# A change to a kernel

A Trainium2 kernel in raw Bass. Each change is traced through the code before it is run; then its result is given, and at the end why.

## The inputs

From the reference program:

~~~python
kernel_name = 'mk_cond_seq_d4_seqx_r4_98c09a'
~~~

The reference program's inputs, by name, type and shape:

~~~text
x: float32 [2, 1024, 256]
cond_1024: float32 [2, 256]
L0_cond_attention_weights: float32 [256, 16]
L0_cond_temperature: float32 [1, 1, 16]
L0_cond_values: float32 [256, 16, 64]
L0_cond_operator: float32 [1024, 256]
L0_cond_ff1: float32 [512, 256]
L0_cond_ff1_bias: float32 [1, 1, 256]
L0_cond_ff2: float32 [256, 256]
L0_cond_ff2_bias: float32 [1, 1, 256]
L0_cond_ln_gamma: float32 [256]
L0_cond_ln_beta: float32 [256]
L1_cond_norm1_w: float32 [256]
L1_cond_film1_w: float32 [256, 512]
L1_cond_film1_b: float32 [512]
L1_cond_q_w: float32 [256, 256]
L1_cond_q_b: float32 [256]
L1_cond_k_w: float32 [256, 256]
L1_cond_k_b: float32 [256]
L1_cond_v_w: float32 [256, 256]
L1_cond_v_b: float32 [256]
L1_cond_proj_w: float32 [256, 256]
L1_cond_proj_b: float32 [256]
L1_cond_norm2_w: float32 [256]
L1_cond_film2_w: float32 [256, 512]
L1_cond_film2_b: float32 [512]
L1_cond_mlp_w1: float32 [256, 1024]
L1_cond_mlp_b1: float32 [1024]
L1_cond_mlp_w2: float32 [1024, 256]
L1_cond_mlp_b2: float32 [256]
L2_cond_ln_g: float32 [256]
L2_cond_ln_b: float32 [256]
L2_cond_Wg: float32 [256, 256]
L2_cond_bg: float32 [256]
L2_cond_Wb: float32 [256, 256]
L2_cond_bb: float32 [256]
L2_cond_Wqkv: float32 [768, 256]
L2_cond_bqkv: float32 [768]
L2_cond_Wp: float32 [256, 256]
L2_cond_bp: float32 [256]
L2_cond_W1: float32 [1024, 256]
L2_cond_b1: float32 [1024]
L2_cond_W2: float32 [256, 1024]
L2_cond_b2: float32 [256]
L3_cond_W_ada: float32 [256, 256]
L3_cond_b_ada: float32 [256]
L3_cond_ln1_g: float32 [256]
L3_cond_ln1_b: float32 [256]
L3_cond_Wqkv: float32 [3072, 256]
L3_cond_qn_g: float32 [64]
L3_cond_qn_b: float32 [64]
L3_cond_kn_g: float32 [64]
L3_cond_kn_b: float32 [64]
L3_cond_Wout: float32 [256, 1024]
L3_cond_mlp_g: float32 [256]
L3_cond_mlp_b: float32 [256]
L3_cond_Wgate: float32 [8, 256]
L3_cond_fc1s: float32 [8, 1024, 256]
L3_cond_b1s: float32 [8, 1024]
L3_cond_fc2s: float32 [8, 256, 1024]
L3_cond_b2s: float32 [8, 256]
~~~

## The kernel

This version passes the check below. Parts that the changes do not touch are left out, as marked.

~~~python
from contextlib import ExitStack
import concourse.bass as bass
from concourse import mybir
F32 = mybir.dt.float32
BF16 = mybir.dt.bfloat16
F32R = mybir.dt.float32r
U32 = mybir.dt.uint32
ALU = mybir.AluOpType
ACT = mybir.ActivationFunctionType
AX = mybir.AxisListType
P = 128
B, S, D = 2, 1024, 256
T = B * S // P
TB = S // P
KF = D // P
C = 512
NC = B * S // C
TC = C // P
H = 16
# ... lines 20 to 23 left out
    def sem(self, name):
        self.held.append(self.nc.alloc_semaphore(name=name))
        return self.held[-1]
# ... lines 27 to 32 left out
class Stage:
    def __init__(self, nc, sems, name):
        self.nc, self.sems, self.name, self.ctx = nc, sems, name, ExitStack()
# ... lines 36 to 40 left out
    def sb(self, name, shape, dt=F32):
        return self.ctx.enter_context(self.nc.sbuf_tensor(f"{self.name}_{name}", shape, dt))
    def ps(self, name, shape=(P, C), dt=F32):
        return self.ctx.enter_context(self.nc.psum_tensor(f"{self.name}_{name}", list(shape), dt))
    def sem(self, name):
        return self.sems.sem(f"{self.name}_{name}")
# ... lines 47 to 49 left out
    with Stage(nc, sems, "load") as s:
        banks = [s.ps(f"turned{i}") for i in range(8)]
        loaded = [s.sem(f"loaded{c}") for c in range(NC)]
# ... lines 53 to 89 left out
        self.raw = s.sb("film_raw", [P, 2, M, B])
        self.loaded, self.summed, self.read, self.made = (s.sem(f"film_{n}") for n in ("loaded", "summed", "read", "made"))
    def sp_load(self, sp):
        w = self.w
        for kf in range(KF):
# ... lines 95 to 109 left out
        g, fb, nw, raw = self.g, self.fb, self.nw, self.raw
# ... lines 111 to 123 left out
class LaterGains:
    HD = 64
# ... lines 126 to 135 left out
        self.loaded, self.kept, self.spread, self.silus, self.cols, self.rows, self.step_, self.read = (
            s.sem(f"later_{n}") for n in ("loaded", "kept", "spread", "silu", "col_sums", "row_sums", "step", "read"))
# ... lines 138 to 140 left out
        for t_, src in ((self.wgT, w2["WgT"]), (self.wbT, w2["WbT"]), (self.waT, w3["WadaT"])):
            sp.dma_start(t_[:, :, :], src.rearrange("(k p) n -> p k n", p=P)).then_inc(self.loaded, 16)
        for t_, src in ((self.lg, w2["lng"]), (self.lb, w2["lnb"]), (self.bg, w2["bg"]), (self.bb, w2["bb"]),
                        (self.ba, w3["bada"]), (self.l1b, w3["l1b"]), (self.l1g, w3["l1g"])):
            sp.dma_start(t_[:, :], columns(src), allow_slow_non_contiguous=True).then_inc(self.loaded, 16)
        for t_, src in ((self.rlg, w2["lng"]), (self.rlb, w2["lnb"]), (self.rbg, w2["bg"]), (self.rbb, w2["bb"])):
# ... lines 147 to 151 left out
        for t_, src in ((g["mlpg"], w3["mlpg"]), (g["mlpb"], w3["mlpb"])):
            sp.dma_start(t_[:, :], columns(src), allow_slow_non_contiguous=True).then_inc(self.kept, 16)
        sp.wait_ge(self.kept, 16 * 2)
    def wait_loaded(self, eng):
        eng.wait_ge(self.loaded, 16 * (3 + 7 + 4 + 8))
# ... lines 157 to 182 left out
    def step(self, dve, ins):
        self.steps += 1
        ins.then_inc(self.step_, 1)
        dve.wait_ge(self.step_, self.steps)
# ... lines 187 to 220 left out
class CentredWeights:
    HD = 64
    NQ = 3 * H * 64
    def __init__(self, s, g, w):
        self.g, self.w = g, w
        self.raw = s.sb("centre_raw", [P, self.NQ])
        self.tree, self.mean = s.sb("centre_tree", [P, 2 * H, self.HD // 2]), s.sb("centre_mean", [P, 2 * H])
        self.sums = 0
        self.loaded, self.kept, self.totals, self.means, self.centred, self.rounded, self.rest = (
            s.sem(f"centre_{n}") for n in ("loaded", "kept", "totals", "means", "centred", "rounded", "rest"))
# ... lines 231 to 245 left out
        src, n = qk, self.HD // 2
# ... lines 247 to 269 left out
        val = [s.sb(f"val_{n}", [P, KF, H * 64], F32R) for n in ("hi", "lo")]
        op = [s.sb(f"op_{n}", [P, FT, D], F32R) for n in ("hi", "lo")]
        ff1 = s.sb("ff1", [P, 2 * KF, D])
        ff1o = [s.sb(f"ff1o_{n}", [P, KF, D], F32R) for n in ("hi", "lo")]
# ... lines 274 to 276 left out
        b1 = s.sb("b1", [P, KF])
        b2, gam, bet = s.sb("b2", [P, D]), s.sb("gam", [P, D]), s.sb("bet", [P, D])
        csum = s.sb("csum", [P, KF, B * S])
        cp = [s.sb(f"csum_{n}", [P, KF, C], F32R) for n in ("hi", "lo")]
# ... lines 281 to 288 left out
        ap = [s.sb(f"aT_{n}", [P, 3, C], F32R) for n in ("hi", "lo")]
        oT = s.sb("oT", [P, KF, C])
        oTp = [s.sb(f"oT_{n}", [P, KF, C], F32R) for n in ("hi", "lo")]
# ... lines 292 to 295 left out
        res = s.sb("res", [P, T, D])
        val32 = res[:, 0:TB, :].rearrange("p t n -> p (t n)").rearrange("p (k n) -> p k n", k=KF)
        op32 = res[:, TB:T, :]
        bank = [s.ps(f"bank{i}") for i in range(8)]
# ... lines 300 to 534 left out
            def step(ins):
                n_ch[0] += 1
                ins.then_inc(ch, 1)
                dve.wait_ge(ch, n_ch[0])
# ... lines 539 to 559 left out
            def rows(c, i):
                w_ = C // PIECES
                cc = slice(c * C + i * w_, c * C + (i + 1) * w_)
                dve.wait_ge(dens, 2 * (c + 1))
                dc = slice(i * w_, (i + 1) * w_)
                step(dve.reciprocal(den[:, c % 2, dc], den[:, c % 2, dc]))
                step(dve.tensor_tensor(att[:, cc], att[:, cc], den[:, c % 2, dc], ALU.mult))
                if i < PIECES - 1:
                    step(dve.tensor_copy(rhl[0:H, c % 2, dc], att[:, cc]))
                else:
                    dve.tensor_copy(rhl[0:H, c % 2, dc], att[:, cc]).then_inc(attr, 1)
# ... lines 571 to 631 left out
        self.xn = s.sb(f"{name}_xn", [P, 2 * TC, D])
# ... lines 633 to 636 left out
    def step(self, dve, ins):
        self.steps += 1
        ins.then_inc(self.chain, 1)
        dve.wait_ge(self.chain, self.steps)
# ... lines 641 to 677 left out
        for kf in range(KF):
# ... lines 679 to 684 left out
        for kf in range(KF):
# ... lines 686 to 708 left out
def rows(ap):
    n = ap.shape[-1]
    return ap.rearrange("(a n) -> a n", a=1).broadcast_to([P, n])
def columns(ap):
    return ap.rearrange("(k p) -> p k", p=P)
def layer1_qkv(nc, sems, g, w, w2):
    with Stage(nc, sems, "l1qkv") as s:
# ... lines 716 to 720 left out
        bank = [s.ps(f"bank{i}") for i in range(8)]
        nt = NormTurn(s, g["X"], g["gain"][:, 0], g["shift"][:, 0], g["ident"], bank[0:2], 1e-6, mean=False)
        kept, loaded, scaled, qks, qkc, vs, vc, qkh, qkl, vh, vl = (s.sem(n) for n in (
            "l2_weights", "loaded", "bias_scaled", "qk_sum", "qk_copied", "v_sum", "v_copied", "qk_hi", "qk_lo", "v_hi", "v_lo"))
# ... lines 725 to 742 left out
        def _(act):
# ... lines 744 to 747 left out
            def qk(c):
                for n, (bias, sc) in enumerate(((bqs, SC), (bk, 1.0))):
                    for m in range(KF):
# ... lines 751 to 753 left out
                        act.activation(full[:, n * KF + m, :], bank[2 + n * KF + m][:, :], ACT.Identity,
                                       bias=bias[:, m:m + 1], scale=sc).then_inc(qkc, 1)
# ... lines 756 to 817 left out
def layer1_attention(nc, sems, g, w):
    with Stage(nc, sems, "l1att") as s:
# ... lines 820 to 822 left out
        pT = [s.sb(f"pT_{n}", [P, 2, TB, C], F32R) for n in ("hi", "lo")]
# ... lines 824 to 828 left out
        (loaded, xbs, scores, maxes, exps, filled, his, emptied, outs, outc, inverse) = (s.sem(n) for n in (
            "loaded", "bias_added", "scores", "maxes", "exps", "ring_filled", "turned_hi", "ring_emptied", "out_sum",
            "out_copied", "inverse"))
        block = s.block()
        def place(part, t, half):
            return pT[part][:, t // TC % 2, half * TC:(half + 1) * TC, (t % TC) * P:(t % TC + 1) * P]
# ... lines 835 to 930 left out
        def _(act):
            def high(t):
# ... lines 933 to 955 left out
def layer1_mlp(nc, sems, g, w):
    F = 4 * D // P
    with Stage(nc, sems, "l1mlp") as s:
        X = g["X"]
        w1, w2 = s.sb("w1", [P, KF, 4 * D]), s.sb("w2", [P, F, D])
        b1, b2 = s.sb("b1", [P, F]), s.sb("b2", [P, D])
        xb = s.sb("xb", [P, T, D])
        y = s.sb("y", [P, 4, C])
        yp = [s.sb(f"y_{n}", [P, 2, F, C], F32R) for n in ("hi", "lo")]
        w1p = [s.sb(f"w1_{n}", [P, KF, 4 * D], F32R) for n in ("hi", "lo")]
        w2p = [s.sb(f"w2_{n}", [P, F, D], F32R) for n in ("hi", "lo")]
        xp = [s.sb(f"x_{n}", [P, 2, KF, C], F32R) for n in ("hi", "lo")]
        bank = [s.ps(f"bank{i}") for i in range(8)]
        nt = NormTurn(s, X, g["gain"][:, 1], g["shift"][:, 1], g["ident"], bank[0:2], 1e-6, mean=False)
        xbs, ups, upc, yhs, yls, downs, downc, whs, wls, xhs, xls = (s.sem(n) for n in (
            "bias_added", "up_sum", "gelu", "gelu_hi", "gelu_lo", "down_sum", "down_added", "weights_hi", "weights_lo",
            "x_hi", "x_lo"))
        wloaded, loaded = [s.sem(f"w{i + 1}_loaded") for i in range(2)], s.sem("biases_loaded")
# ... lines 974 to 999 left out
        def _(act):
            def high(quads):
                for q in quads:
                    src, hi, lo = quarters[q]
# ... lines 1004 to 1023 left out
        def _(pe):
            nt.pe_turn(pe, 0)
            def down(c):
                pe.wait_ge(yls, (c + 1) * F)
                pe.wait_ge(wls, 8)
                if c >= 1:
                    pe.wait_ge(downc, c * TC)
                for t in range(TC):
                    for j in range(F):
                        for i, (a, b) in enumerate(PASSES):
                            mm = pe.matmul(bank[6 + t // 2][:, (t % 2) * D:(t % 2 + 1) * D],
                                           yp[a][:, c % 2, j, t * P:(t + 1) * P], w2p[b][:, j, :],
                                           start=j == 0 and i == 0, stop=j == F - 1 and i == 2)
                    if t % 2:
                        mm.then_inc(downs, 1)
# ... lines 1039 to 1058 left out
        def _(dve):
            nt.dve_start(dve)
            def split(c):
# ... lines 1062 to 1093 left out
class Heads:
# ... lines 1095 to 1109 left out
        self.loaded = [s.sem(f"loaded{i}") for i in range(2)]
        self.vloaded = [s.sem(f"v_loaded{i}") for i in range(2)]
        self.stored = [s.sem(f"stored{i}") for i in range(2)]
# ... lines 1113 to 1120 left out
    def sp_program(self, sp):
        def load(n):
            u = n % 2
            self.need(sp, self.scores, TB * (n - 1))
            for p_ in range(2):
                for c in range(2):
                    r = slice(c * self.hd, (c + 1) * self.hd)
                    sp.dma_start(self.Q[r, u, p_, :].bitcast(F32), self.q[p_, n, :, :]).then_inc(self.loaded[u], 16)
                    sp.dma_start(self.K[r, u, p_, :].bitcast(F32), self.k[p_, n, :, c * C:(c + 1) * C]).then_inc(self.loaded[u], 16)
# ... lines 1130 to 1194 left out
    def empty(self, eng, g, half):
# ... lines 1196 to 1200 left out
        dst = self.pT[:, n % 2, :, at:at + P // 2]
        src = self.ring[half][:, :].rearrange("p (k q) -> p k q", k=TB)
# ... lines 1203 to 1245 left out
class NarrowPairs:
# ... lines 1247 to 1265 left out
        self.loaded = [s.sem(f"loaded{i}") for i in range(self.SLOTS)]
        self.stored = [s.sem(f"stored{i}") for i in range(2)]
# ... lines 1268 to 1280 left out
    def sp_program(self, sp):
        hd = self.hd
        def load(m):
            u = m % self.SLOTS
            self.need(sp, self.scores, 4 * TB * (m - self.SLOTS + 1))
            if m < self.SLOTS:
                sp.wait_ge(self.ones, 2 * (m + 1))
            for h in range(2):
                n, r = 2 * m + h, 64 * h
                sp.dma_start(self.Q[r:r + 2 * hd, u, :].bitcast(F32),
                             self.q[n, :, :, :].rearrange("p d s -> (p d) s")).then_inc(self.loaded[u], 16)
                sp.dma_start(self.K[r + hd:r + 3 * hd, u, :].bitcast(F32),
                             self.k[n, :, :, :].rearrange("p d s -> (p d) s")).then_inc(self.loaded[u], 16)
                sp.dma_start(self.Q[r + 2 * hd:r + 3 * hd, u, :].bitcast(F32), self.q[n, 0, :, :]).then_inc(self.loaded[u], 16)
                sp.dma_start(self.K[r:r + hd, u, :].bitcast(F32), self.k[n, 0, :, :]).then_inc(self.loaded[u], 16)
# ... lines 1296 to 1437 left out
def layer2_qkv(nc, sems, g, w):
    HD = D // H
    with Stage(nc, sems, "l2qkv") as s:
# ... lines 1441 to 1444 left out
        hi, lo = s.sb("hi", [P, 2, 4, C], F32R), s.sb("lo", [P, 2, 4, C], F32R)
        bank = [s.ps(f"bank{i}") for i in range(8)]
        nt = NormTurn(s, X, g["gain2"], g["shift2"], g["ident"], bank[0:2], 1e-5)
        sums, fulls, his, los, stored, vs, vc = (s.sem(n) for n in (
# ... lines 1449 to 1464 left out
        def _(act):
            nt.act_start(act)
            def qk(c):
                for n in range(4):
# ... lines 1469 to 1472 left out
                    act.activation(full[:, c % 2, n, :], bank[2 + n][:, :], ACT.Identity,
                                   bias=bc[:, m, i:i + 1]).then_inc(fulls, 1)
# ... lines 1475 to 1504 left out
        def _(dve):
            nt.dve_start(dve)
            bv = br[:, 2:3 * D:3].rearrange("p (h d) -> p h d", h=H)
            def split(c):
# ... lines 1509 to 1525 left out
def heads_stage(nc, sems, g, name, form, parts, V, out, hd, vscale, w3=None):
# ... lines 1527 to 1552 left out
        bank = [s.ps(f"bank{i}") for i in range(4)]
        loaded = [s.sem(f"loaded{i}") for i in range(2)]
# ... lines 1555 to 1584 left out
def layer2_out(nc, sems, g, out, w):
# ... lines 1586 to 1589 left out
    with Stage(nc, sems, "l2out") as s:
# ... lines 1591 to 1595 left out
        xn = s.sb("xn", [P, T, D])
        bank = [s.ps(f"bank{i}") for i in range(4)]
        loaded, inv_loaded = ([s.sem(f"{n}{i}") for i in range(NC)] for n in ("loaded", "inverses_loaded"))
# ... lines 1599 to 1604 left out
        def _(sp):
# ... lines 1606 to 1608 left out
            def load(c, to, sem, view):
                b, at = c * C // S, c * C % S
                for j in range(J):
                    n0 = b * H + j * HJ
                    sp.dma_start(to[:, c, j, :], view(n0, at)).then_inc(sem[c], 16)
# ... lines 1614 to 1635 left out
        def _(dve):
# ... lines 1637 to 1643 left out
            def finish(c):
                for t in range(c * TC, (c + 1) * TC):
                    dve.wait_ge(normed, t + 1)
                    dve.tensor_tensor(xn[:, t, :], xn[:, t, :], g["rgain2"][:, t // TB, :], ALU.mult).then_inc(gained, 1)
                for t in range(c * TC, (c + 1) * TC):
                    dve.wait_ge(gained, t + 1)
                    dve.wait_ge(shifted, t + 1)
                    dve.tensor_tensor(X[:, t, :], X[:, t, :], xn[:, t, :], ALU.add).then_inc(done, 1)
# ... lines 1652 to 1678 left out
        def _(act):
            for c in range(NC):
# ... lines 1681 to 1684 left out
                for t in range(c * TC, (c + 1) * TC):
                    act.activation(xn[:, t, :], X[:, t, :], ACT.Identity, bias=nmean[:, t:t + 1],
                                   scale=rstd[:, t:t + 1]).then_inc(normed, 1)
        @block.gpsimd
        def _(pool):
            pool.wait_ge(bl, 16)
# ... lines 1691 to 1695 left out
class NormTurnParts(NormTurn):
    def __init__(self, *args, **kw):
        super().__init__(*args, **kw)
        s, name = args[0], kw.get("name", "norm")
        self.parts = [s.sb(f"{name}_{n}", [P, NC, KF, C], F32R) for n in ("hi", "lo")]
        self.written, self.split = s.sem(f"{name}_written"), s.sem(f"{name}_split")
    def act_scale(self, act, c):
        b = c * C // S
        if c >= self.bufs:
            act.wait_ge(self.split, (c - self.bufs + 1) * KF)
        for kf in range(KF):
            act.wait_ge(self.turned, c * KF + kf + 1)
            for to, sem in ((self.out[:, c % self.bufs, kf, :], self.written), (self.parts[0][:, c, kf, :], self.ready)):
                act.activation(to, self.banks[kf][:, :], ACT.Identity, bias=self.shift[:, kf, b:b + 1],
                               scale=self.gain[:, kf, b:b + 1]).then_inc(sem, 1)
    def dve_split(self, dve, c):
        for kf in range(KF):
            dve.wait_ge(self.written, c * KF + kf + 1)
            dve.wait_ge(self.ready, c * KF + kf + 1)
            dve.tensor_tensor(self.parts[1][:, c, kf, :], self.out[:, c % self.bufs, kf, :],
                              self.parts[0][:, c, kf, :].bitcast(F32), ALU.subtract).then_inc(self.split, 1)
    def wait_split(self, eng, c):
        eng.wait_ge(self.split, (c + 1) * KF)
def layer3_qkv(nc, sems, g, w):
    HD, W = 64, H * 64
    LATER = {1: 2, 3: 3}
    with Stage(nc, sems, "l3qkv") as s:
        X, wp, ident = g["X"], (g["w3hi"], g["w3lo"]), g["ident"]
        tb = s.ps("turns", (P, W))
# ... lines 1725 to 1728 left out
        xn = s.sb("xn", [P, 2 * W])
# ... lines 1730 to 1732 left out
        hi, lo = s.sb("hi", [P, 2, W], F32R), s.sb("lo", [P, 2, W], F32R)
# ... lines 1734 to 1736 left out
        stored, vstored = [s.sem(f"stored{i}") for i in range(2)], [s.sem(f"v_stored{i}") for i in range(2)]
        block = s.block()
        @block.sync
        def _(sp):
            for tt in range(T):
# ... lines 1742 to 1744 left out
                for i in range(2):
                    for part, src, made in ((0, hi, his), (1, lo, los)):
                        sp.wait_ge(made, 2 * tt + i + 1)
                        sp.dma_start(g["q3k3"][i][part, b * H:(b + 1) * H, :, at:at + P].rearrange("(j a) d s -> (a d) j s", a=2),
                                     src[:, i, :].bitcast(F32).rearrange("p (j s) -> p j s", j=8)).then_inc(stored[i], 16)
            for i in range(2):
                sp.wait_ge(stored[i], T * 32)
                sp.wait_ge(vstored[i], T // 2 * 16)
        @block.tensor
        def _(pe):
# ... lines 1755 to 1769 left out
            for tt in range(T):
# ... lines 1771 to 1773 left out
                for j in range(6):
                    i, half = divmod(j, 2)
# ... lines 1776 to 1799 left out
        def _(act):
# ... lines 1801 to 1803 left out
            def round_hi(tt, i):
                act.wait_ge(fulls, 2 * tt + i + 1)
                if tt >= 1:
                    act.wait_ge(stored[i], tt * 32)
                act.activation(hi[:, i, :], full[:, i, :], ACT.Copy).then_inc(his, 1)
            for tt in range(T):
# ... lines 1810 to 1813 left out
                for i in range(2):
                    act.wait_ge(sums, tt * 2 + i + 1)
                    act.activation(qk[:, tt % 2, i * W:(i + 1) * W], sumb[i][:, :], ACT.Copy).then_inc(copied, 1)
# ... lines 1817 to 1826 left out
                act.activation(vsb[:, tt % 2, :], sumb[2][:, :], ACT.Copy).then_inc(vc, 1)
# ... lines 1828 to 1836 left out
            def step(ins):
                n[0] += 1
                ins.then_inc(ch, 1)
                dve.wait_ge(ch, n[0])
# ... lines 1841 to 1872 left out
        def _(pool):
            for tt in range(T):
                for i in range(2):
                    if tt >= 1:
                        pool.wait_ge(stored[i], tt * 32)
                    pool.wait_ge(his, 2 * tt + i + 1)
                    pool.tensor_tensor(lo[:, i, :], full[:, i, :], hi[:, i, :].bitcast(F32), ALU.subtract).then_inc(los, 1)
E = 8
CAP = B * S // E
# ... lines 1882 to 1917 stand in the diff
        lb, cb = s.ps("logits"), s.ps("counts")
        y, spare = s.sb("y", [P, F, CAP]), s.sb("spare", [P, 2, KF * 2 * CAP])
        xT = [y[:, :, :].rearrange("p f c -> p (f c)"), spare[:, :, :].rearrange("p a n -> p (a n)")]
        xn = s.sb("xn", [P, T, D])
        st, mv, rstd = s.sb("st", [P, T, 6]), s.sb("mv", [P, T, 2]), s.sb("rstd", [P, T])
        lg = s.sb("lg", [P, T, E])
# ... lines 1924 to 1934 left out
        val = s.sb("val", [P, E, T, VALS], BF16)
        rest = s.sb("rest", [P, E, T])
        oh = s.sb("onehot", [P, OHS, CAP], BF16)
        nmean = s.sb("nmean", [P, T])
        part = s.sb("part", [P, 2, CT, VALS])
        (turned, copied, lgs, exped, summed, inverse, root, normed, made, ch, counts, cntd, gturned, posd, ohd, picked, vald,
         stored, ln, centred, split) = (s.sem(n) for n in (
             "turned", "copied", "logits_made", "exp", "gates_made", "inverse", "root", "normed", "masks_made", "chain",
             "counted", "counts_summed", "gates_turned", "pos_turned", "onehots", "picked", "values", "stored", "ln_chain", "centred",
# ... lines 1944 to 1950 stand in the diff
        res = spare[:, 1, :].rearrange("p (u h d) -> p u h d", u=2, h=CT)
# ... lines 1952 to 1958 stand in the diff
        block = s.block()
# ... lines 1960 to 1980 stand in the diff
            pool.wait_ge(made, 1)
            v = tmp[:, :].rearrange("p (e t) -> p e t", e=E)
            pool.affine_select(out=v, in_=v, compare_op=ALU.is_ge, fill=0.0, base=0, pattern=[[-T, E], [0, T]],
                               channel_multiplier=1).then_inc(made, 1)
            pool.wait_ge(made, 2)
            pool.affine_select(out=same[:, :].rearrange("p (e t) -> p e t", e=E), in_=v, compare_op=ALU.is_ge, fill=0.0,
                               base=T - 1, pattern=[[T, E], [0, T]], channel_multiplier=-1).then_inc(made, 1)
# ... lines 1988 to 2002 left out
            pool.tensor_copy(vv[:, :, :, 2], gate[:, :, :]).then_inc(split, 1)
            pool.wait_ge(split, 1)
            pool.tensor_tensor(rest[:, :, :], gate[:, :, :], vv[:, :, :, 2], ALU.subtract).then_inc(split, 1)
            pool.wait_ge(split, 2)
            pool.tensor_copy(vv[:, :, :, 3], rest[:, :, :]).then_inc(split, 1)
            pool.wait_ge(split, 3)
# ... lines 2009 to 2019 stand in the diff
                if e >= 3:
                    pool.wait_ge(tturned, e - 2)
                for h in range(CT):
                    pool.indirect_dma_start(tok[:, u, h, :], None, g["tokn"],
                                            bass.IndirectOffsetOnAxis(ap=idx[:, e, h:h + 1], axis=0)).then_inc(gl[u], 16)
            def scatter(e):
                pool.wait_ge(gated, (e + 1) * CT)
                if e >= 1:
                    pool.wait_ge(scattered, 16 * e * CT)
                for h in range(CT):
                    pool.indirect_dma_start(out, bass.IndirectOffsetOnAxis(ap=idx[:, e, h:h + 1], axis=0),
                                            res[:, e % 2, h, :], None, compute_op=ALU.add).then_inc(scattered, 16)
            pool.wait_ge(stored, 32)
            gather(0)
            gather(1)
            for e in range(E):
# ... lines 2036 to 2043 stand in the diff
                    scatter(e - 1)
            scatter(E - 1)
            pool.wait_ge(scattered, 16 * E * CT)
        @block.tensor
        def _(pe):
            for n in range(NC * KF):
                c, kf = divmod(n, KF)
# ... lines 2051 to 2069 left out
            pe.matmul(cb[:, 2:4], below[:, :], cnt[:, :], start=True, stop=True).then_inc(cntd, 1)
            pe.wait_ge(counts, STEPS + 3)
            pe.matmul(cb[:, 0:1], below[:, :], cnt[:, 0:1], start=True, stop=True).then_inc(cntd, 1)
            pe.wait_ge(posd, 1)
# ... lines 2074 to 2086 stand in the diff
                pe.wait_ge(gl[e % 3], 16 * CT * (e // 3 + 1))
                if e >= 1:
                    pe.wait_ge(gts, e * KF)
                for kf in range(KF):
                    for h in range(CT):
                        mm = pe.transpose(tb[:, kf * CAP + h * P:kf * CAP + (h + 1) * P],
                                          tok[:, e % 3, h, kf * P:(kf + 1) * P], ident[:, :])
# ... lines 2094 to 2102 stand in the diff
                        j = q * 2 + i
                        for kf in range(KF):
                            for p_, (a, b) in enumerate(PASSES):
                                mm = pe.matmul(ub[n % 3][:, i * CAP:(i + 1) * CAP],
                                               ew.w1T[a][:, e % 2, kf * 4 * D + j * P:kf * 4 * D + (j + 1) * P],
                                               gp[b][:, e % 2, kf, :], start=kf == 0 and p_ == 0,
                                               stop=kf == KF - 1 and p_ == 2)
# ... lines 2110 to 2116 stand in the diff
                    for j in range(F):
                        for p_, (a, b) in enumerate(PASSES):
                            mm = pe.matmul(db[:, h * D:(h + 1) * D], yp[a][:, e % 2, j, h * P:(h + 1) * P],
                                           ew.w2T[b][:, e % 2, j * D:(j + 1) * D], start=j == 0 and p_ == 0,
                                           stop=j == F - 1 and p_ == 2)
                mm.then_inc(downs, 1)
# ... lines 2123 to 2144 stand in the diff
            for t in range(T):
                act.activation(xn[:, t, :], X[:, t, :], ACT.Identity, bias=nmean[:, t:t + 1],
                               scale=rstd[:, t:t + 1]).then_inc(normed, 1)
            def tokens(e):
# ... lines 2149 to 2180 stand in the diff
            def step(ins):
                n[0] += 1
                ins.then_inc(ch, 1)
                dve.wait_ge(ch, n[0])
            for m in range(NC * KF):
                c, kf = divmod(m, KF)
# ... lines 2187 to 2191 left out
            dve.tensor_tensor(lg[:, :, :], lv, mx[:, :].unsqueeze(2).broadcast_to([P, T, E]), ALU.subtract).then_inc(exped, 1)
# ... lines 2193 to 2195 left out
            dve.tensor_tensor(gate[:, :, :].rearrange("p e t -> p t e"), lg[:, :, :],
                              tot[:, :].unsqueeze(2).broadcast_to([P, T, E]), ALU.mult).then_inc(summed, 1)
# ... lines 2198 to 2244 left out
            step(dve.tensor_copy(off[:, 0:1], cb[:, 0:1]))
            step(dve.tensor_tensor_scan(rank[:, :], sel[:, :], zero[:, :], off[:, 0:1], ALU.add, ALU.add))
            step(dve.tensor_tensor(rank[:, :], rank[:, :], sel[:, :], ALU.mult))
            dve.tensor_scalar(pos[:, :], rank[:, :], -1.0, None, ALU.add).then_inc(posd, 1)
# ... lines 2249 to 2292 stand in the diff
            tokens(0)
# ... lines 2294 to 2312 stand in the diff
            ff2="ff2", b2="ff2_bias", gam="ln_gamma", bet="ln_beta"),
    1: dict(n1w="norm1_w", f1w="film1_w", f1b="film1_b", qw="q_w", qb="q_b", kw="k_w", kb="k_b", vw="v_w", vb="v_b",
            pw="proj_w", pb="proj_b", n2w="norm2_w", f2w="film2_w", f2b="film2_b", w1="mlp_w1", b1="mlp_b1",
            w2="mlp_w2", b2="mlp_b2"),
    2: dict(lng="ln_g", lnb="ln_b", WgT="Wg", bg="bg", WbT="Wb", bb="bb", WqkvT="Wqkv", bqkv="bqkv", WpT="Wp", bp="bp"),
    3: dict(WadaT="W_ada", bada="b_ada", l1g="ln1_g", l1b="ln1_b", WqkvT="Wqkv", qng="qn_g", qnb="qn_b", kng="kn_g",
            knb="kn_b", WoutT="Wout", mlpg="mlp_g", mlpb="mlp_b", WgateT="Wgate", fc1T="fc1s", b1="b1s", fc2T="fc2s",
            b2="b2s"),
}
def build(nc, d, out):
# ... lines 2323 to 2328 left out
    with ExitStack() as always:
        def sb(ctx, name, shape, dt=F32):
            g[name] = ctx.enter_context(nc.sbuf_tensor(name, shape, dt))
# ... lines 2332 to 2337 left out
        for name, shape in (("mlpg", [P, KF]), ("mlpb", [P, KF]), ("headln", [P, 4]), ("gain2", [P, KF, B]),
                            ("shift2", [P, KF, B]), ("gain3", [P, KF, B]), ("shift3", [P, KF, B]), ("wgateT", [P, KF * E]),
                            ("cgate", [P, E, CT])):
# ... lines 2341 to 2362 left out
                        g[name] = [c2.enter_context(nc.sbuf_tensor(f"l1_{name}_{n}", shape, F32R)) for n in ("hi", "lo")]
# ... lines 2364 to 2381 left out
        with Semaphores(nc) as sems:
            with ExitStack() as c1:
                ew = ExpertWeights(nc, sems, lambda n, shape, dt=F32: c1.enter_context(nc.sbuf_tensor(n, shape, dt)), w[3])
                layer3_experts(nc, sems, g, w[3], rows_out, ew)
# ... lines 2386 to 2401 left out
~~~

## The check

Each version is built for the chip and then run in the instruction-level simulator with its race detector on. The run must end, and the outputs must be finite and agree with the reference within bounds. A version can fail by a data race, a semaphore race, a deadlock, NaN or inf, wrong values, a read of memory that it has not written, or a refusal by the build. The simulator fills memory that was never written with NaN and refuses most reads of bytes that still belong to an earlier tile.

## Change 1, to the kernel above

~~~diff
--- before.py
+++ after.py
@@ -1882,36 +1882,43 @@
 CT = CAP // P
 class ExpertWeights:
     F = 4 * D // P
-    QW = 8
+    QW = 4
     def __init__(self, nc, sems, sb, w):
         self.w = w
         F = self.F
         self.n1, self.n2 = sb("moe_n1", [P, 2, KF * 4 * D]), sb("moe_n2", [P, 2, F * D])
         self.w1T = [sb(f"moe_w1T_{n}", [P, 2, KF * 4 * D], F32R) for n in ("hi", "lo")]
         self.w2T = [sb(f"moe_w2T_{n}", [P, 2, F * D], F32R) for n in ("hi", "lo")]
-        self.loaded = [sems.sem(f"moe_weights{i}") for i in range(2)]
-        self.high, self.split = (sems.sem(f"moe_weights_{n}") for n in ("hi", "lo"))
-    def load(self, sp, e):
+        self.loaded = [[sems.sem(f"moe_w{m + 1}_loaded{i}") for i in range(2)] for m in range(2)]
+        self.high = [sems.sem(f"moe_w{m + 1}_hi") for m in range(2)]
+        self.split = [sems.sem(f"moe_w{m + 1}_lo") for m in range(2)]
+    def load(self, sp, e, m):
         if e >= 2:
-            sp.wait_ge(self.split, (e - 1) * self.QW)
-        for dst, src in ((self.n1, "fc1T"), (self.n2, "fc2T")):
-            to = dst[:, e % 2, :].rearrange("p (k n) -> p k n", n=self.w[src].shape[2])
-            sp.dma_start(to, self.w[src][e, :, :].rearrange("(k p) n -> p k n", p=P)).then_inc(self.loaded[e % 2], 16)
-    def wait_loaded(self, eng, e):
-        eng.wait_ge(self.loaded[e % 2], 32 * (e // 2 + 1))
-    def raw(self, e, q):
-        h = self.QW // 2
-        return self.n1[:, e % 2, q * C:(q + 1) * C] if q < h else self.n2[:, e % 2, (q - h) * C:(q - h + 1) * C]
-    def place(self, part, e, q):
-        h = self.QW // 2
-        w1T, w2T = self.w1T[part], self.w2T[part]
-        return w1T[:, e % 2, q * C:(q + 1) * C] if q < h else w2T[:, e % 2, (q - h) * C:(q - h + 1) * C]
+            sp.wait_ge(self.split[m], (e - 1) * self.QW)
+        dst, src = ((self.n1, "fc1T"), (self.n2, "fc2T"))[m]
+        to = dst[:, e % 2, :].rearrange("p (k n) -> p k n", n=self.w[src].shape[2])
+        sp.dma_start(to, self.w[src][e, :, :].rearrange("(k p) n -> p k n", p=P)).then_inc(self.loaded[m][e % 2], 16)
+    def round_high(self, act, e, m, q):
+        if q == 0:
+            act.wait_ge(self.loaded[m][e % 2], 16 * (e // 2 + 1))
+        act.activation(self.place(0, e, m, q), self.raw(e, m, q), ACT.Copy).then_inc(self.high[m], 1)
+    def low(self, eng, e, m, q):
+        eng.wait_ge(self.high[m], e * self.QW + q + 1)
+        eng.tensor_tensor(self.place(1, e, m, q), self.raw(e, m, q), self.place(0, e, m, q).bitcast(F32),
+                          ALU.subtract).then_inc(self.split[m], 1)
+    def wait_split(self, eng, e, m):
+        eng.wait_ge(self.split[m], (e + 1) * self.QW)
+    def raw(self, e, m, q):
+        return (self.n1, self.n2)[m][:, e % 2, q * C:(q + 1) * C]
+    def place(self, part, e, m, q):
+        return (self.w1T, self.w2T)[m][part][:, e % 2, q * C:(q + 1) * C]
 def layer3_experts(nc, sems, g, w, out, ew):
     VALS = 6
-    OHS = 8
+    OHS = T
     STEPS = 15
     AHEAD = 3
     F, QW = ew.F, ew.QW
+    PAIRS = F // 2
     with Stage(nc, sems, "choose") as s:
         X, ident = g["X"], g["ident"]
         bank = [s.ps(f"bank{i}") for i in range(6)]
@@ -1944,7 +1951,7 @@
              "gate_parts"))
         indexed = s.sem("indexed")
         idx, cgate = g["idx"], g["cgate"]
-        b1, b2 = s.sb("b1", [P, 2, F]), s.sb("b2", [P, 2, D])
+        b1, b2 = s.sb("b1", [P, E, F]), xn[:, T - E:T, :]
         tok = xn[:, 0:3 * CT, :].rearrange("p (u h) d -> p u h d", u=3)
         gT = spare[:, 0, :].rearrange("p (u k c) -> p u k c", u=2, k=KF)
         gp = [s.sb(f"gT_{n}", [P, 2, KF, CAP], F32R) for n in ("hi", "lo")]
@@ -1952,7 +1959,7 @@
         yp = [s.sb(f"y_{n}", [P, 2, F, CAP], F32R) for n in ("hi", "lo")]
         tb, db = bank[0], bank[1]
         ub = [bank[4], bank[5], lb]
-        bl = [s.sem(f"biases{i}") for i in range(2)]
+        bl = s.sem("biases_loaded")
         gl = [s.sem(f"gathered{i}") for i in range(3)]
         (tturned, gts, ghs, gls, yhs, yls, ups, gelus, downs, biased, gated, scattered) = (s.sem(n) for n in (
             "tokens_turned", "tokens_scaled", "tokens_hi", "tokens_lo", "y_hi", "y_lo", "up_sum", "gelu", "down_sum", "biased", "gated", "scattered"))
@@ -1960,21 +1967,25 @@
         @block.sync
         def _(sp):
             ov = out.rearrange("(t p) d -> p t d", p=P)
-            ew.load(sp, 0)
+            for m in range(2):
+                ew.load(sp, 0, m)
             sp.dma_start(ov, X[:, :, :]).then_inc(stored, 16)
-            ew.load(sp, 1)
-            ew.load(sp, 2)
+            for m in range(2):
+                ew.load(sp, 1, m)
+            for e in range(E):
+                sp.dma_start(b1[:, e, :], columns(w["b1"][e, :]), allow_slow_non_contiguous=True).then_inc(bl, 16)
+            for m in range(2):
+                ew.load(sp, 2, m)
             sp.wait_ge(normed, T)
             sp.dma_start(g["tokn"].rearrange("(t p) d -> p t d", p=P), xn[:, :, :]).then_inc(stored, 16)
+            sp.wait_ge(stored, 32)
             for e in range(E):
-                u = e % 2
-                if e >= 2:
-                    sp.wait_ge(gelus, (e - 1) * F)
-                    sp.wait_ge(biased, (e - 1) * CT)
-                sp.dma_start(b1[:, u, :], columns(w["b1"][e, :]), allow_slow_non_contiguous=True).then_inc(bl[u], 16)
-                sp.dma_start(b2[:, u, :], rows(w["b2"][e, :])).then_inc(bl[u], 16)
-                if 2 < e + 1 < E:
-                    ew.load(sp, e + 1)
+                sp.dma_start(b2[:, e, :], rows(w["b2"][e, :])).then_inc(bl, 16)
+            ew.load(sp, 3, 0)
+            for e in range(3, E):
+                if e + 1 < E:
+                    ew.load(sp, e + 1, 0)
+                ew.load(sp, e, 1)
         @block.gpsimd
         def _(pool):
             pool.memset(tmp[:, :], 1.0).then_inc(made, 1)
@@ -2009,11 +2020,10 @@
             pool.tensor_tensor(rest[:, :, :], rest[:, :, :], vv[:, :, :, 3], ALU.subtract).then_inc(split, 1)
             pool.wait_ge(split, 4)
             pool.tensor_copy(vv[:, :, :, 4], rest[:, :, :]).then_inc(vald, 1)
-            for n in range(2 * ew.QW):
-                e, q = divmod(n, ew.QW)
-                pool.wait_ge(ew.high, n + 1)
-                pool.tensor_tensor(ew.place(1, e, q), ew.raw(e, q), ew.place(0, e, q).bitcast(F32),
-                                   ALU.subtract).then_inc(ew.split, 1)
+            for e in range(2):
+                for m in range(2):
+                    for q in range(QW):
+                        ew.low(pool, e, m, q)
             def gather(e):
                 u = e % 3
                 pool.wait_ge(indexed, e + 1)
@@ -2036,8 +2046,7 @@
                 if e + 2 < E:
                     gather(e + 2)
                 for j in range(F):
-                    n = e * F + j
-                    pool.wait_ge(yhs, n + 1)
+                    pool.wait_ge(yhs, e * PAIRS + j // 2 + 1)
                     pool.tensor_tensor(yp[1][:, e % 2, j, :], y[:, j, :], yp[0][:, e % 2, j, :].bitcast(F32),
                                        ALU.subtract).then_inc(yls, 1)
                 if e >= 1:
@@ -2074,13 +2083,14 @@
             pe.transpose(bank[1][:, 0:P], pos[:, :], ident[:, :]).then_inc(posd, 1)
             pe.wait_ge(vald, 1)
             def pick(e):
-                for t in range(T):
-                    n = e * T + t
-                    pe.wait_ge(ohd, n + 1)
-                    for half in range(CT):
-                        mm = pe.matmul(bank[2 + half][:, e * VALS:(e + 1) * VALS], oh[:, n % OHS, half * P:(half + 1) * P],
-                                       val[:, e, t, :], start=t == 0, stop=t == T - 1)
-                    mm.then_inc(picked, 1)
+                for half in range(CT):
+                    for t in range(T):
+                        n = e * T + t
+                        pe.wait_ge(ohd, n + 1)
+                        mm = pe.matmul(bank[2 + e % 2][:, (e * CT + half) * VALS:(e * CT + half + 1) * VALS],
+                                       oh[:, n % OHS, half * P:(half + 1) * P], val[:, e, t, :], start=t == 0, stop=t == T - 1)
+                        if half == CT - 1:
+                            mm.then_inc(picked, 1)
             for e in range(AHEAD):
                 pick(e)
             def tokens(e):
@@ -2094,9 +2104,11 @@
                 mm.then_inc(tturned, 1)
             def up(e):
                 pe.wait_ge(gls, (e + 1) * KF)
-                pe.wait_ge(ew.split, e * QW + QW // 2)
-                for q in range(F // 2):
-                    n = e * (F // 2) + q
+                ew.wait_split(pe, e, 0)
+                for q in range(PAIRS):
+                    if q == 2 and e + 1 < E:
+                        tokens(e + 1)
+                    n = e * PAIRS + q
                     if n >= 3:
                         pe.wait_ge(gelus, (n - 2) * 2)
                     for i in range(2):
@@ -2110,7 +2122,7 @@
                     mm.then_inc(ups, 1)
             def down(e):
                 pe.wait_ge(yls, (e + 1) * F)
-                pe.wait_ge(ew.split, (e + 1) * QW)
+                ew.wait_split(pe, e, 1)
                 if e >= 1:
                     pe.wait_ge(biased, e * CT)
                 for h in range(CT):
@@ -2123,22 +2135,19 @@
             tokens(0)
             for e in range(E):
                 up(e)
+                if e >= 1:
+                    down(e - 1)
                 if e + AHEAD < E:
                     pick(e + AHEAD)
-                if e + 1 < E:
-                    tokens(e + 1)
-                if e >= 1:
-                    down(e - 1)
             down(E - 1)
         @block.scalar
         def _(act):
             act.wait_ge(exped, 1)
             act.activation(lg[:, :, :], lg[:, :, :], ACT.Exp).then_inc(exped, 1)
-            for n in range(2 * ew.QW):
-                e, q = divmod(n, ew.QW)
-                if q == 0:
-                    ew.wait_loaded(act, e)
-                act.activation(ew.place(0, e, q), ew.raw(e, q), ACT.Copy).then_inc(ew.high, 1)
+            for e in range(2):
+                for m in range(2):
+                    for q in range(QW):
+                        ew.round_high(act, e, m, q)
             act.wait_ge(inverse, 1)
             act.activation(rstd[:, :], rstd[:, :], ACT.Sqrt).then_inc(root, 1)
             act.wait_ge(centred, 1)
@@ -2149,32 +2158,28 @@
                 act.wait_ge(tturned, e + 1)
                 if e >= 2:
                     act.wait_ge(gls, (e - 1) * KF)
+                    act.wait_ge(ups, (e - 1) * PAIRS)
                 for kf in range(KF):
-                    act.activation(gT[:, e % 2, kf, :], tb[:, kf * CAP:(kf + 1) * CAP], ACT.Identity,
-                                   bias=g["mlpb"][:, kf:kf + 1], scale=g["mlpg"][:, kf:kf + 1]).then_inc(gts, 1)
-            def weights(e, part):
-                for q in range(part * QW // 2, (part + 1) * QW // 2):
-                    if q == 0:
-                        ew.wait_loaded(act, e)
-                    act.activation(ew.place(0, e, q), ew.raw(e, q), ACT.Copy).then_inc(ew.high, 1)
+                    for to, sem in ((gT[:, e % 2, kf, :], gts), (gp[0][:, e % 2, kf, :], ghs)):
+                        act.activation(to, tb[:, kf * CAP:(kf + 1) * CAP], ACT.Identity,
+                                       bias=g["mlpb"][:, kf:kf + 1], scale=g["mlpg"][:, kf:kf + 1]).then_inc(sem, 1)
             tokens(0)
+            act.wait_ge(bl, 16 * 2 * E)
             for e in range(E):
-                act.wait_ge(bl[e % 2], 32 * (e // 2 + 1))
-                for j in range(F):
-                    n = e * (F // 2) + j // 2
-                    act.wait_ge(ups, n + 1)
-                    if e >= 1:
-                        act.wait_ge(yls, (e - 1) * F + j + 1)
-                    act.activation(y[:, j, :], ub[n % 3][:, (j % 2) * CAP:(j % 2 + 1) * CAP], ACT.Gelu_apprx_tanh,
-                                   bias=b1[:, e % 2, j:j + 1]).then_inc(gelus, 1)
-                if e + 1 < E:
-                    if e >= 1:
-                        act.wait_ge(ups, e * (F // 2))
-                        weights(e + 1, 0)
-                    tokens(e + 1)
-                    if e >= 1:
-                        act.wait_ge(downs, e)
-                        weights(e + 1, 1)
+                for q in range(PAIRS):
+                    act.wait_ge(ups, e * PAIRS + q + 1)
+                    for j in (2 * q, 2 * q + 1):
+                        if e >= 1:
+                            act.wait_ge(yls, (e - 1) * F + j + 1)
+                        act.activation(y[:, j, :], ub[(e * PAIRS + q) % 3][:, (j % 2) * CAP:(j % 2 + 1) * CAP],
+                                       ACT.Gelu_apprx_tanh, bias=b1[:, e, j:j + 1]).then_inc(gelus, 1)
+                    if q == 2 and e + 1 < E:
+                        tokens(e + 1)
+                    for i in range(2):
+                        if q < 2 and 2 <= e + 1 < E:
+                            ew.round_high(act, e + 1, 0, 2 * q + i)
+                        if q >= 2 and e >= 2:
+                            ew.round_high(act, e, 1, 2 * (q - 2) + i)
         @block.vector
         def _(dve):
             n = [0]
@@ -2249,44 +2254,40 @@
             dve.wait_ge(posd, 2)
             step(dve.tensor_copy(posT[:, :], bank[1][:, 0:P]))
             dve.wait_ge(made, 5)
-            def choose(e):
+            def mark(e):
                 for m in range(e * T, (e + 1) * T):
                     if m >= OHS:
                         dve.wait_ge(picked, m - OHS + 1)
                     dve.tensor_scalar(oh[:, m % OHS, :], slots[:, :], posT[:, m:m + 1], None, ALU.is_equal).then_inc(ohd, 1)
+            def indices(e):
                 dve.wait_ge(picked, (e + 1) * T)
                 for half in range(CT):
                     p_ = part[:, e % 2, half, :]
-                    step(dve.tensor_copy(p_, bank[2 + half][:, e * VALS:(e + 1) * VALS]))
+                    step(dve.tensor_copy(p_, bank[2 + e % 2][:, (e * CT + half) * VALS:(e * CT + half + 1) * VALS]))
                     step(dve.tensor_reduce(cgate[:, e, half:half + 1], p_[:, 2:5], AX.X, ALU.add))
                     ins = dve.tensor_tensor(idx[:, e, half:half + 1], p_[:, 0:1], p_[:, 1:2], ALU.add)
                 ins.then_inc(indexed, 1)
-            for e in range(AHEAD):
-                choose(e)
-            def weights(e, part):
-                for q in range(part * QW // 2, (part + 1) * QW // 2):
-                    n = e * QW + q
-                    dve.wait_ge(ew.high, n + 1)
-                    dve.tensor_tensor(ew.place(1, e, q), ew.raw(e, q), ew.place(0, e, q).bitcast(F32),
-                                      ALU.subtract).then_inc(ew.split, 1)
+            mark(0)
+            for e in range(1, AHEAD):
+                mark(e)
+                indices(e - 1)
+            indices(AHEAD - 1)
             def tokens(e):
-                if e >= 2:
-                    dve.wait_ge(ups, (e - 1) * (F // 2))
                 for kf in range(KF):
                     dve.wait_ge(gts, e * KF + kf + 1)
-                    dve.tensor_copy(gp[0][:, e % 2, kf, :], gT[:, e % 2, kf, :]).then_inc(ghs, 1)
-                for kf in range(KF):
                     dve.wait_ge(ghs, e * KF + kf + 1)
+                    if kf == 0 and e >= 2:
+                        dve.wait_ge(ups, (e - 1) * PAIRS)
                     dve.tensor_tensor(gp[1][:, e % 2, kf, :], gT[:, e % 2, kf, :], gp[0][:, e % 2, kf, :].bitcast(F32),
                                       ALU.subtract).then_inc(gls, 1)
             def gated_result(e):
                 u = e % 2
                 dve.wait_ge(downs, e + 1)
-                dve.wait_ge(bl[u], 32 * (e // 2 + 1))
+                dve.wait_ge(bl, 16 * 2 * E)
                 if e >= 2:
                     dve.wait_ge(scattered, 16 * CT * (e - 1))
                 for h in range(CT):
-                    dve.tensor_tensor(res[:, u, h, :], db[:, h * D:(h + 1) * D], b2[:, u, :], ALU.add).then_inc(biased, 1)
+                    dve.tensor_tensor(res[:, u, h, :], db[:, h * D:(h + 1) * D], b2[:, e, :], ALU.add).then_inc(biased, 1)
                 for h in range(CT):
                     dve.wait_ge(biased, e * CT + h + 1)
                     dve.tensor_scalar(res[:, u, h, :], res[:, u, h, :], cgate[:, e, h:h + 1], None, ALU.mult).then_inc(gated, 1)
@@ -2294,19 +2295,22 @@
             for e in range(E):
                 if e >= 2:
                     dve.wait_ge(downs, e - 1)
-                for j in range(F):
-                    dve.wait_ge(gelus, e * F + j + 1)
-                    dve.tensor_copy(yp[0][:, e % 2, j, :], y[:, j, :]).then_inc(yhs, 1)
+                for q in range(PAIRS):
+                    dve.wait_ge(gelus, e * F + 2 * q + 2)
+                    dve.tensor_copy(yp[0][:, e % 2, 2 * q:2 * q + 2, :], y[:, 2 * q:2 * q + 2, :]).then_inc(yhs, 1)
+                    if q == 0 and e >= 1 and e + AHEAD - 1 < E:
+                        indices(e + AHEAD - 1)
+                    if q == 2 and e + 1 < E:
+                        tokens(e + 1)
+                    for i in range(2):
+                        if q < 2 and 2 <= e + 1 < E:
+                            ew.low(dve, e + 1, 0, 2 * q + i)
+                        if q >= 2 and e >= 2:
+                            ew.low(dve, e, 1, 2 * (q - 2) + i)
                 if e + AHEAD < E:
-                    choose(e + AHEAD)
-                if 1 <= e < E - 1:
-                    weights(e + 1, 0)
-                if e + 1 < E:
-                    tokens(e + 1)
+                    mark(e + AHEAD)
                 if e >= 1:
                     gated_result(e - 1)
-                if 1 <= e < E - 1:
-                    weights(e + 1, 1)
             gated_result(E - 1)
 SHORT = {
     0: dict(aw="attention_weights", temp="temperature", val="values", op="operator", ff1="ff1", b1="ff1_bias",
~~~

### Trace

1. Hunks in order.
   - `ExpertWeights`: `QW` goes 8→4, and `loaded`, `high` and `split` become per matrix `m`. `load`, `round_high`, `low`, `wait_split`, `raw` and `place` take `m`.
   - `OHS` goes 8→16, and `PAIRS`=4 is added.
   - `b1` becomes `[P,E,F]`, `b2` becomes a view of `xn[:,8:16,:]`, and `bl` becomes one semaphore.
   - SP gets a new load order.
   - Pool: `low` for experts 0 and 1, and `yhs` counted in pairs.
   - PE: `pick` is half-major in `bank[2+e%2]`, `tokens(e+1)` moves inside `up(e)`, and `down(e-1)` comes before `pick`.
   - ACT: writes `gp[0]` straight from `tb`, and weight rounding is interleaved without a `downs` wait.
   - DVE: `choose` splits into `mark` and `indices`, and `tokens`, `low` and the paired `yp[0]` copies are rearranged.

2. Constants: T=16, E=8, CAP=256, CT=2, KF=2, F=8, C=512. `n1` has 2048 columns per slot, so `q*C` with q 0..3 covers it, and `n2` is the same. The calls `2*q+i` for q<2 and `2*(q-2)+i` for q≥2 each give 0..3, so every quarter is covered.

3. Space. `oh` grows by 4096 B, `b1` by 192 B, and the removed `b2` frees 2048 B: net +2240 B per partition. The large printed items are weights 98304, X 16384, xn 16384, y 8192, spare 8192, gp 8192, yp 32768 and oh 8192, which make 196608 B against about 212992. The small ones printed are a few KiB. The left-out allocations keep the total from being formed, so some uncertainty remains.

4. Is `xn[8:16]` free when `b2` lands? SP waits `normed` ≥ 16, stores xn to `tokn`, then `sp.wait_ge(stored, 32)`. Both stores (16 each) must have finished, so the read of xn is over. `tok` is xn[0:6], which is disjoint. `bl` receives 8+8 DMAs = 256, and both readers wait `16 * 2 * E` = 256. Only the full total is used, so no partial count can mislead.

5. SP order against deadlock.
   - `load(2,m)` needs `split[m]`≥4, which Pool supplies.
   - `load(3,0)` needs 8, also Pool.
   - e=3: `load(4,0)` needs `split[0]`≥12, from `low(dve,2,0)` at DVE e=1. `load(3,1)` needs `split[1]`≥8, from Pool.
   - e=4: `load(5,0)` needs 16 (DVE e=2), and `load(4,1)` needs `split[1]`≥12 (DVE e=2, q≥2).
   - Last: `load(7,1)` needs 24, from `low(5,1)` at DVE e=5.
   - Consumers: `round_high(4,0)` runs at ACT e=3 and `round_high(3,1)` at ACT e=3, q≥2. Each load depends only on earlier iterations.
   - Startup: ACT waits `bl` after `normed`, so SP can reach it. No cycle.

6. Raw slot reuse: `load` waits `split[m]`, whose increments follow both the rounding and the subtraction. `loaded[m][e%2]` never has two transfers in flight, since the earlier one was consumed first. Counts 16·(e//2+1) match.

7. ACT lost `downs`. Can `round_high(e,1,·)` overwrite `w2T[0][e%2]` while `down(e-2)` reads it? PE order is up(e-1), down(e-2), pick, up(e). ACT at q=2 has waited `ups` ≥ 4e+3, signalled by a matmul of up(e). The tensor-engine page of the Trainium skill says matmuls complete in program order, so down(e-2) has ended. For w1, ACT at e has waited `ups` ≥ 4e+1, past up(e-1), the last reader of slot (e+1)%2. `low` waits `high[m]`, so it inherits both.

8. Do Pool and DVE increments of `split` mix? For m=0, DVE's ninth needs gelus 10, hence up(1), which waited for 8. For m=1, DVE's ninth comes at e=2 after gelus whose ACT waited on `yls`. Pool raised `yls` in instructions behind `low(1,1)`. Each Q7 core runs its share in order and completion needs all eight, so the earlier instruction completed first. The wait of 8 is unambiguous.

9. `tb` is now read twice per kf, yet PE `tokens` waits only `gts` ≥ 2e. Could the second read, signalled by `ghs`, still run when PE rewrites bank 0? tokens(e+1) sits in up(e) at q==2, after `pe.wait_ge(gls, (e + 1) * KF)`. DVE raises `gls` only after `dve.wait_ge(ghs, e * KF + kf + 1)`, so for e the last ACT read has finished. This is closed by the `gls` wait rather than by `gts`.

10. `gp[0][e%2]` overwritten by ACT: `gls` ≥ (e-1)·2 covers DVE's read of e-2, and `ups` ≥ (e-1)·4 covers up(e-2). `gp[1]` has the same `ups` wait on DVE. `gT` is covered by `gls`. `gp[0]` reaches PE through `ghs` → DVE → `gls`. An Identity activation from PSUM into an F32R SBUF tile is legal for ScalarE.

11. `pick` now places both halves in one bank. Half 0 runs t=0..15 to its stop, then half 1 starts. `start` clears bits but not data, and half 0's sum is complete, so it survives. Columns end at (15+1)·6=96, inside the bank.

12. Bank conflict between `pick` and `indices`? DVE order is mark0, mark1, indices0, mark2, indices1, indices2. pick(2) writes bank 2 only after `ohd` ≥ 33, from mark(2), after indices(0)'s stepped copies. pick(3) (bank 3) needs mark(3), after indices(1). Middle: pick(5) (bank 3) needs mark(5) at DVE e=2 end, after indices(3). Last: pick(7) needs mark(7) at e=4, after indices(5), run at e=3. Reads of one bank meet writes only of the other.

13. `oh` ring: half-major order needs all 16 one-hots alive, and `OHS = T` gives that. mark(1) at m=16 waits `picked` ≥ 1, incremented in half 1, after both uses. mark(0) needs no wait, so half 0 can finish. No deadlock.

14. Pairs: `yhs` waited as 4e+j//2+1, and DVE copies after gelus 8e+2q+2. y[j] reuse waits `yls` ≥ 8(e-1)+j+1, and Pool's `yls` followed `yhs`, so DVE's read has ended too. `yp[0][e%2]` waits `downs` ≥ e-1, and down(e-2) precedes up(e) on PE. `ub` reuse waits gelus (n-2)·2, which covers both halves of n-3.

15. Cross-engine progress, e=1: PE pick(3) needs mark(3), the end of DVE e=0. up(1) then frees gelus, DVE copies, and indices(3) waits `picked` 64, already issued. Pool gather(3) needs `indexed` 4, then makes yls for e=1. down(0) needs yls 8 and split[1] 4. gated_result(0) follows mark(4), which waits `picked` up to 64. e=7: no tokens or indices remain, `low(7,1)` comes at q≥2, then down(7) and gated_result(7) close. `indices` covers 3..7 at e=1..5, and `mark` covers 3..7 at e=0..4.

16. Weighing: no fault was found. The riskiest new access is ACT's second read of `tb` under a `gts`-only wait, closed by `pe.wait_ge(gls, (e + 1) * KF)`. Next is the dropped `downs` wait, closed by PE program order. The unprinted allocations leave a small risk of overflow. The forecast is a pass.

Verdict before the run: it passes the check (chance of passing: 87 in 100).

### Result

The version passed the check. It also gave the right result on a Trainium2 chip.

## Why change 1 passed

A near version failed with a data race:

~~~text
PsumBankConflict: PSUM bank conflict (core 0): DVE READ(choose_bank2) and the earlier PE WRITE(choose_bank2) both use PSUM bank 2, partitions 0-31, and nothing orders them: the earlier instruction is PE instruction #11447 and engine DVE is only synchronized with PE instructions through #11440.
Prior Instruction I-25837 :  PE Matmult wait:S[choose_onehots]>=20 out=[dt.float32@choose_bank2_set+6:[[512, 128], [1, 6]]] in=[dt.bfloat16@choose_val_set+114:[[768, 128], [1, 6]], dt.bfloat16@choose_onehot_set+768:[[4096, 128], [1, 128]]] start_tensor_calc=False stop_tensor_calc=False tile_size=(128, 128) tile_position=(0, 0) 
[cut]
~~~

From that version to this one:

~~~diff
--- before.py
+++ after.py
@@ -2084,11 +2084,12 @@
             pe.wait_ge(vald, 1)
             def pick(e):
-                for t in range(T):
-                    n = e * T + t
-                    pe.wait_ge(ohd, n + 1)
-                    for half in range(CT):
-                        mm = pe.matmul(bank[2 + half][:, e * VALS:(e + 1) * VALS], oh[:, n % OHS, half * P:(half + 1) * P],
-                                       val[:, e, t, :], start=t == 0, stop=t == T - 1)
-                    mm.then_inc(picked, 1)
+                for half in range(CT):
+                    for t in range(T):
+                        n = e * T + t
+                        pe.wait_ge(ohd, n + 1)
+                        mm = pe.matmul(bank[2 + e % 2][:, (e * CT + half) * VALS:(e * CT + half + 1) * VALS],
+                                       oh[:, n % OHS, half * P:(half + 1) * P], val[:, e, t, :], start=t == 0, stop=t == T - 1)
+                        if half == CT - 1:
+                            mm.then_inc(picked, 1)
             for e in range(AHEAD):
                 pick(e)
@@ -2263,5 +2264,5 @@
                 for half in range(CT):
                     p_ = part[:, e % 2, half, :]
-                    step(dve.tensor_copy(p_, bank[2 + half][:, e * VALS:(e + 1) * VALS]))
+                    step(dve.tensor_copy(p_, bank[2 + e % 2][:, (e * CT + half) * VALS:(e * CT + half + 1) * VALS]))
                     step(dve.tensor_reduce(cgate[:, e, half:half + 1], p_[:, 2:5], AX.X, ALU.add))
                     ins = dve.tensor_tensor(idx[:, e, half:half + 1], p_[:, 0:1], p_[:, 1:2], ALU.add)
~~~

The easiest place to break is the overlap of `mark(e)` with `indices(e - 1)`. DVE marks expert 1 before it reads expert 0's sums, so PE is free to run pick(1) during that read.

The near version put each half in `bank[2 + half]`, so every expert wrote both banks. The printed Matmult fits pick(1): `wait:S[choose_onehots]>=20` gives n=19, the output offset 6 is expert 1, and 114 = 96 + 3·6 gives t=3. DVE's `picked` wait of 16 reaches only the end of pick(0). That is likely #11440: six matmuls for t=0..2, then #11447 is half 0 of t=3.

`bank[2 + e % 2]` sends pick(1) to bank 3 while expert 0 is read from bank 2. The next writer of bank 2, pick(2), waits `ohd` ≥ 33. That comes from mark(2), after indices(0)'s stepped copies. Later, indices(e+2) runs in DVE iteration e, and pick(e+4) needs the mark made in iteration e+1.

With `start=t == 0` kept in each half, sharing a bank also needs the half-major loop. By the Trainium skill's PSUM page, a second `start` in one bank clears the first group's bits, so interleaved halves would overwrite sums (not run). The deciding rule, in both message and page: two engines on one bank and quadrant must be ordered. The page adds that this holds even at different columns.

The trace in hindsight. The forecast was right. Step 12 decided it: it follows the bank of each `pick` against each `indices` through the prologue, a middle trip and the last. Step 11 closes the companion risk of two accumulation groups in one bank. Step 3's space total rested on left-out allocations. The passing build settles that doubt. The pass also agrees with steps 7 and 9 on the dropped `downs` wait and the second read of `tb`, though their own arguments carry them.

To carry over. When a change lets one engine read expert e-1's PSUM sums while PE may already write expert e's, check the bank of both, not the columns. If two accumulation groups that each use `start` then share a bank and quadrant, check that one stops before the other starts.
